# Vector-engine rework in the decoder: shorter reciprocal square root, next batch's norm moved earlier, attention outputs read directly from PSUM, two-pass output transposes, new logits bank

A Trainium2 kernel in raw Bass, reviewed for correctness before it was run.

## The reference

~~~python
import numpy as np
import jax
import jax.numpy as jnp
def _softmax(x, axis=-1):
    return jax.nn.softmax(x, axis=axis)
def _gelu(x):
    return jax.nn.gelu(x, approximate=True)
def _silu(x):
    return jax.nn.silu(x)
def _sigmoid(x):
    return jax.nn.sigmoid(x)
def _layernorm(x, axis=-1, eps=1e-05):
    m = jnp.mean(x, axis=axis, keepdims=True)
    v = jnp.var(x, axis=axis, keepdims=True)
    return (x - m) / jnp.sqrt(v + eps)
def _scatter_add(tgt, idx, src, axis=0):
    return tgt.at[idx].add(src)
def _segment_sum(src, seg, n):
    return jax.ops.segment_sum(src, seg, n)
kernel_name = 'mk_decoder_preln_d1_seqx_r4_4f6002'
def setup_inputs(seed: int=0):
    np.random.seed(seed)
    _w = jnp.asarray
    def _rec_inputs():
        import jax
        import jax.numpy as jnp
        _rk = jax.random.key(seed)
        x = 7.22e-05 + 1 * jax.random.normal(jax.random.fold_in(_rk, 1), (4, 512, 256), jnp.float32)
        _lenS = 512 - jax.random.randint(jax.random.fold_in(_rk, 7), (4,), 0, max(1, 512 // 4) + 1, jnp.int32)
        _lenS2 = 64 - jax.random.randint(jax.random.fold_in(_rk, 8), (4,), 0, max(1, 64 // 4) + 1, jnp.int32)
        _ctx_1024P = jax.random.normal(jax.random.fold_in(_rk, 11), (4, 16, 256), jnp.float32)
        _ctx_1024c = jax.random.dirichlet(jax.random.fold_in(_rk, 511), 0.3 * jnp.ones((16,), jnp.float32), (4, 64))
        _ctx_1024t = jnp.einsum('bsk,bkd->bsd', _ctx_1024c, _ctx_1024P)
        _ctx_1024t = _ctx_1024t * jax.lax.rsqrt(jnp.mean(jnp.square(_ctx_1024t)) + 1e-12) * 0.953939
        ctx_1024 = 4.13588e-05 + 0.999923 * (_ctx_1024t + 0.3 * jax.random.normal(jax.random.fold_in(_rk, 611), (4, 64, 256), jnp.float32))
        return (x, ctx_1024)
    x, ctx_1024 = _rec_inputs()
    def _L0_attn_setup():
        import jax, jax.numpy as jnp
        import numpy as np
        NUM_HEADS = 16
        WINDOW = 32
        HIDDEN = 256
        HEAD_DIM = HIDDEN // NUM_HEADS
        key = jax.random.key(seed)
        ks = jax.random.split(key, 9)
        B, S, H = (2, 512, HIDDEN)
        s = 0.02
        return {'hidden_states': jax.random.normal(ks[0], (B, S, H), jnp.float32), 'Wq': jax.random.normal(ks[1], (H, H), jnp.float32) * s, 'bq': jnp.zeros((H,), jnp.float32), 'Wk': jax.random.normal(ks[2], (H, H), jnp.float32) * s, 'bk': jnp.zeros((H,), jnp.float32), 'Wv': jax.random.normal(ks[3], (H, H), jnp.float32) * s, 'bv': jnp.zeros((H,), jnp.float32), 'Wo': jax.random.normal(ks[4], (H, H), jnp.float32) * s, 'bo': jnp.zeros((H,), jnp.float32)}
    _L0_attn_all = _L0_attn_setup()
    _L0_attn_in = {k: v for k, v in _L0_attn_all.items() if k in ('Wq', 'bq', 'Wk', 'bk', 'Wv', 'bv', 'Wo', 'bo')}
    del _L0_attn_all
    def _L0_xattn_setup():
        import jax, jax.numpy as jnp
        import numpy as np
        HEADS = 16
        EMBED = 256
        HEAD_DIM = EMBED // HEADS
        key = jax.random.key(seed)
        ks = jax.random.split(key, 11)
        B, S, E = (4, 512, EMBED)
        s = 1.0 / np.sqrt(E)
        return {'query': jax.random.normal(ks[0], (B, S, E), jnp.float32), 'key': jax.random.normal(ks[1], (B, S, E), jnp.float32), 'value': jax.random.normal(ks[2], (B, S, E), jnp.float32), 'Wq': jax.random.normal(ks[3], (E, E), jnp.float32) * s, 'bq': jax.random.normal(ks[4], (E,), jnp.float32) * s, 'Wk': jax.random.normal(ks[5], (E, E), jnp.float32) * s, 'bk': jax.random.normal(ks[6], (E,), jnp.float32) * s, 'Wv': jax.random.normal(ks[7], (E, E), jnp.float32) * s, 'bv': jax.random.normal(ks[8], (E,), jnp.float32) * s, 'Wo': jax.random.normal(ks[9], (E, E), jnp.float32) * s, 'bo': jax.random.normal(ks[10], (E,), jnp.float32) * s}
    _L0_xattn_all = _L0_xattn_setup()
    _L0_xattn_in = {k: v for k, v in _L0_xattn_all.items() if k in ('Wq', 'bq', 'Wk', 'bk', 'Wv', 'bv', 'Wo', 'bo')}
    del _L0_xattn_all
    def _L0_ffn_setup():
        import jax, jax.numpy as jnp
        import numpy as np
        H = 256
        I = 512
        E = 32
        B, S = (4, 512)
        def _grouped_mm(a, w, group_sizes):
            return jax.lax.ragged_dot(a, w, group_sizes)
        def _swiglu(x, gw, uw, dw):
            return jax.nn.silu(x @ gw) * (x @ uw) @ dw
        key = jax.random.key(seed)
        ks = jax.random.split(key, 8)
        scale = 0.02
        inp = {'hidden_states': jax.random.normal(ks[0], (B, S, H), dtype=jnp.float32), 'gate_w': jax.random.normal(ks[1], (H, E), dtype=jnp.float32) * scale, 'shared_gate_w': jax.random.normal(ks[2], (H, I), dtype=jnp.float32) * scale, 'shared_up_w': jax.random.normal(ks[3], (H, I), dtype=jnp.float32) * scale, 'shared_down_w': jax.random.normal(ks[4], (I, H), dtype=jnp.float32) * scale, 'routed_gate_w': jax.random.normal(ks[5], (E, H, I), dtype=jnp.float32) * scale, 'routed_up_w': jax.random.normal(ks[6], (E, H, I), dtype=jnp.float32) * scale, 'routed_down_w': jax.random.normal(ks[7], (E, I, H), dtype=jnp.float32) * scale}
        return inp
    _L0_ffn_all = _L0_ffn_setup()
    _L0_ffn_in = {k: v for k, v in _L0_ffn_all.items() if k in ('gate_w', 'shared_gate_w', 'shared_up_w', 'shared_down_w', 'routed_gate_w', 'routed_up_w', 'routed_down_w')}
    del _L0_ffn_all
    return {'x': x, 'ctx_1024': ctx_1024, 'L0_attn_Wq': _L0_attn_in['Wq'], 'L0_attn_bq': _L0_attn_in['bq'], 'L0_attn_Wk': _L0_attn_in['Wk'], 'L0_attn_bk': _L0_attn_in['bk'], 'L0_attn_Wv': _L0_attn_in['Wv'], 'L0_attn_bv': _L0_attn_in['bv'], 'L0_attn_Wo': _L0_attn_in['Wo'], 'L0_attn_bo': _L0_attn_in['bo'], 'L0_xattn_Wq': _L0_xattn_in['Wq'], 'L0_xattn_bq': _L0_xattn_in['bq'], 'L0_xattn_Wk': _L0_xattn_in['Wk'], 'L0_xattn_bk': _L0_xattn_in['bk'], 'L0_xattn_Wv': _L0_xattn_in['Wv'], 'L0_xattn_bv': _L0_xattn_in['bv'], 'L0_xattn_Wo': _L0_xattn_in['Wo'], 'L0_xattn_bo': _L0_xattn_in['bo'], 'L0_ffn_gate_w': _L0_ffn_in['gate_w'], 'L0_ffn_shared_gate_w': _L0_ffn_in['shared_gate_w'], 'L0_ffn_shared_up_w': _L0_ffn_in['shared_up_w'], 'L0_ffn_shared_down_w': _L0_ffn_in['shared_down_w'], 'L0_ffn_routed_gate_w': _L0_ffn_in['routed_gate_w'], 'L0_ffn_routed_up_w': _L0_ffn_in['routed_up_w'], 'L0_ffn_routed_down_w': _L0_ffn_in['routed_down_w']}
def reference(x, ctx_1024, L0_attn_Wq, L0_attn_bq, L0_attn_Wk, L0_attn_bk, L0_attn_Wv, L0_attn_bv, L0_attn_Wo, L0_attn_bo, L0_xattn_Wq, L0_xattn_bq, L0_xattn_Wk, L0_xattn_bk, L0_xattn_Wv, L0_xattn_bv, L0_xattn_Wo, L0_xattn_bo, L0_ffn_gate_w, L0_ffn_shared_gate_w, L0_ffn_shared_up_w, L0_ffn_shared_down_w, L0_ffn_routed_gate_w, L0_ffn_routed_up_w, L0_ffn_routed_down_w):
    import jax
    import jax.numpy as jnp
    def _L0_attn_ref(hidden_states, Wq, bq, Wk, bk, Wv, bv, Wo, bo):
        import jax, jax.numpy as jnp
        import numpy as np
        NUM_HEADS = 16
        WINDOW = 32
        HIDDEN = 256
        HEAD_DIM = HIDDEN // NUM_HEADS
        B, S, H = hidden_states.shape
        scale = jnp.sqrt(jnp.asarray(HEAD_DIM, hidden_states.dtype))
        q = (hidden_states @ Wq.T + bq).reshape(B, S, NUM_HEADS, HEAD_DIM)
        k = (hidden_states @ Wk.T + bk).reshape(B, S, NUM_HEADS, HEAD_DIM)
        v = (hidden_states @ Wv.T + bv).reshape(B, S, NUM_HEADS, HEAD_DIM)
        scores = jnp.einsum('bihd,bjhd->bhij', q, k) / scale
        blk = jnp.arange(S) // WINDOW
        allowed = blk[:, None] >= blk[None, :]
        scores = jnp.where(allowed, scores, jnp.zeros((), scores.dtype))
        probs = jax.nn.softmax(scores, axis=-1)
        ctx = jnp.einsum('bhij,bjhd->bihd', probs, v).reshape(B, S, H)
        return ctx @ Wo.T + bo
    def _L0_xattn_ref(query, key, value, Wq, bq, Wk, bk, Wv, bv, Wo, bo):
        import jax, jax.numpy as jnp
        import numpy as np
        HEADS = 16
        EMBED = 256
        HEAD_DIM = EMBED // HEADS
        B, Sq, E = query.shape
        Sk = key.shape[1]
        H, D = (HEADS, HEAD_DIM)
        q = (query @ Wq.T + bq).reshape(B, Sq, H, D)
        k = (key @ Wk.T + bk).reshape(B, Sk, H, D)
        v = (value @ Wv.T + bv).reshape(B, Sk, H, D)
        scores = jnp.einsum('bqhd,bkhd->bhqk', q, k) / np.sqrt(D).astype(jnp.float32)
        attn = jax.nn.softmax(scores, axis=-1)
        out = jnp.einsum('bhqk,bkhd->bqhd', attn, v).reshape(B, Sq, E)
        return out @ Wo.T + bo
    def _L0_ffn_ref(hidden_states, gate_w, shared_gate_w, shared_up_w, shared_down_w, routed_gate_w, routed_up_w, routed_down_w):
        import jax, jax.numpy as jnp
        import numpy as np
        H = 256
        I = 512
        E = 32
        B, S = (4, 512)
        def _grouped_mm(a, w, group_sizes):
            return jax.lax.ragged_dot(a, w, group_sizes)
        def _swiglu(x, gw, uw, dw):
            return jax.nn.silu(x @ gw) * (x @ uw) @ dw
        b, s, h = hidden_states.shape
        x = hidden_states.reshape(-1, h)
        shared_out = _swiglu(x, shared_gate_w, shared_up_w, shared_down_w)
        logits = x @ gate_w
        topk_ids = jnp.argmax(logits, axis=-1)
        topk_val = jnp.max(logits, axis=-1)
        scores = jax.nn.sigmoid(topk_val)[:, None]
        xs = x * scores
        tokens_per_expert = jnp.zeros((E,), jnp.int32).at[topk_ids].add(1)
        order = jnp.argsort(topk_ids)
        sorted_x = xs[order]
        g = _grouped_mm(sorted_x, routed_gate_w, tokens_per_expert)
        u = _grouped_mm(sorted_x, routed_up_w, tokens_per_expert)
        d = _grouped_mm(jax.nn.silu(g) * u, routed_down_w, tokens_per_expert)
        inv = jnp.argsort(order)
        routed_out = d[inv]
        return (shared_out + routed_out).reshape(b, s, h)
    x = x + _L0_attn_ref(_layernorm(x, axis=-1), L0_attn_Wq, L0_attn_bq, L0_attn_Wk, L0_attn_bk, L0_attn_Wv, L0_attn_bv, L0_attn_Wo, L0_attn_bo)
    x = x + _L0_xattn_ref(_layernorm(x, axis=-1), ctx_1024, ctx_1024, L0_xattn_Wq, L0_xattn_bq, L0_xattn_Wk, L0_xattn_bk, L0_xattn_Wv, L0_xattn_bv, L0_xattn_Wo, L0_xattn_bo)
    x = x + _L0_ffn_ref(_layernorm(x, axis=-1), L0_ffn_gate_w, L0_ffn_shared_gate_w, L0_ffn_shared_up_w, L0_ffn_shared_down_w, L0_ffn_routed_gate_w, L0_ffn_routed_up_w, L0_ffn_routed_down_w)
    return x
_drawn_inputs = setup_inputs
def setup_inputs(seed=0):
    import zlib
    import numpy as np
    out = dict(_drawn_inputs(seed))
    spreads = {'L0_attn_bq': (0.0, 0.8),
     'L0_attn_bk': (0.0, 0.8),
     'L0_attn_bv': (0.0, 0.291),
     'L0_attn_bo': (0.0, 0.1)}
    factors = {'L0_attn_Wq': 8.0,
     'L0_attn_Wk': 8.0,
     'L0_attn_Wv': 8.0,
     'L0_xattn_bq': 4.054,
     'L0_xattn_bk': 8.0,
     'L0_ffn_gate_w': 6.394,
     'L0_ffn_shared_gate_w': 2.78,
     'L0_ffn_shared_up_w': 2.75,
     'L0_ffn_shared_down_w': 2.728,
     'L0_ffn_routed_gate_w': 6.528,
     'L0_ffn_routed_up_w': 6.495,
     'L0_ffn_routed_down_w': 6.504}
    for name, (base, spread) in spreads.items():
        noise = np.random.default_rng([zlib.crc32(name.encode()), seed]).standard_normal(out[name].shape)
        drawn = base * np.exp(spread * noise) if base else spread * noise
        out[name] = jnp.asarray(drawn.astype(out[name].dtype))
    for name, factor in factors.items():
        out[name] = (out[name] * factor).astype(out[name].dtype)
    return out
~~~

## The kernel before

This version passed the check below.

Parts that the change does not touch are left out, as marked.

~~~python
from contextlib import ExitStack, nullcontext
import numpy as np
import concourse.bass as bass
from concourse import mybir
ALU = mybir.AluOpType
ACT = mybir.ActivationFunctionType
AX = mybir.AxisListType
F32 = mybir.dt.float32
F32R = mybir.dt.float32r
BF16 = mybir.dt.bfloat16
I32 = mybir.dt.int32
U32 = mybir.dt.uint32
P = 128
B, S, H = 4, 512, 256
HEADS, D = 16, 16
SC = 64
EXPERTS, INNER = 32, 512
QT = S // P
TILES = B * QT
HC = H // P
IC = INNER // P
GROUPS = HEADS // 4
PAIRS = HEADS // 2
OVER = TILES - 1
CHUNKS = TILES
COLUMNS = CHUNKS * EXPERTS
DEPTH = 8
RING = 4
EPS = 1e-5
SCALE = D ** -0.5
BIG = 1e30
STEPS_PER_BATCH = 61
VCONSTS = 14
CONSTS = 18
NOBODY = 2 * B * S
RSQRT_MAGIC = 0x5F3759DF
WIDTH = D + 1
VROW = HEADS * WIDTH
WCOLS = {"qkv": (HC, 3 * H), "o": (HC, H), "xq": (HC, H), "xkv": (HC, 2 * H), "xo": (HC, H),
         "gu": (HC, 2 * INNER), "dn": (IC, H), "gate": (HC, P)}
WORDER = ("xkv", "qkv", "gu", "o", "xq", "xo", "gate", "dn")
GPSIMD_SPLITS = ("gu", "dn")
WPARTS = {"qkv": ((0, H, SCALE), (H, 3 * H, 1.0)), "xq": ((0, H, SCALE),)}
BCOLS = {"qkv": 3 * H, "o": H, "xq": H, "xkv": 2 * H, "xo": H}
class Bank:
    def __init__(self, tile, ready, done):
        self.tile, self.ready, self.done, self.order = tile, ready, done, {}
    def free(self, key, b):
        return b * len(self.order) + (self.order[key] + 1)
    def filled(self, key, b):
        return b * len(self.order) + (self.order[key] + 1)
    def emptied(self, key, b):
        return b * len(self.order) + (self.order[key] + 2)
    def cleared(self, b):
        return b * len(self.order) + 1
def projection_jobs():
    order = [("xT", 1, 0), ("xT", 1, 1), ("qk", 0), ("v", 0), ("qk", 1), ("v", 1), ("xT", 1, 2), ("xT", 1, 3)]
    for t in range(QT):
        if t == QT - 1:
# ... lines 60 to 64 left out
def output_steps():
    return [("o2", 0), ("o2", 1), ("pr", 0), ("o2", 2), ("pr", 1), ("o2", 3), ("pr", 2), ("pr", 3)]
def output_jobs(s):
    jobs = [("oT", s, t) for t in range(QT)] + [(k, s, t) for k, t in output_steps()]
    return [("ctxT",), *jobs, ("ctxkv",)] if s == 1 else jobs
CROSS = [("x", 0), ("x", 1), ("j", 0), ("p", 0), ("x", 2), ("p", 1), ("x", 3), ("c", 0), ("k", 0), ("p", 2), ("c", 1), ("m", 0),
# ... lines 71 to 81 left out
EXPJOBS = [[(0, 0)], [(1, 0), (3, 3 * P)], [(2, 0)]]
EXPCOLS = [4 * P, 4 * P, 2 * P]
PBASE = [0, 4 * P, 8 * P]
KTCOL = {0: 0, 1: 4 * P, 3: 7 * P, 2: 8 * P}
PCOLS = 10 * P
KTORDER = [0, 1, 3, 2]
def build_decoder(nc, x, ctx_in, weights, biases, experts_w, rows, table, out):
    with ExitStack() as stack:
        memory = {"next": -(-nc.sbuf_base // 32) * 32}
        offset = {}
        def sb(name, shape, dt=F32, over=None, skip=0):
            size = int(np.prod(shape[1:])) * (2 if dt == BF16 else 4)
            if over is None:
# ... lines 95 to 99 left out
        def sem(name):
            return stack.enter_context(nc.semaphore(name))
# ... lines 102 to 209 left out
        for name, shape in {"e15": (EXPERTS, OVER), "cum": (EXPERTS, EXPERTS), "nov": (EXPERTS,), "end": (EXPERTS,),
                            "o15": (OVER, EXPERTS), "n15": (OVER, EXPERTS), "oe": (OVER,), "on": (OVER,),
                            "oc": (OVER,)}.items():
            n = shape[0] * (shape[1] if len(shape) > 1 else 1)
            v = big[:, at:at + n]
            place[name] = v if len(shape) == 1 else v.rearrange("p (a b) -> p a b", a=shape[0])
            at += n
        assert at <= QT * HEADS * 64
        def bank(name):
            tile = stack.enter_context(nc.psum_tensor(name, [P, 512], F32))
            return Bank(tile, sem(name + "_ready"), sem(name + "_done"))
        misc = [bank(f"misc{i}") for i in range(2)]
        smax = [bank(f"smax{i}") for i in range(2)]
        sexp = [bank(f"sexp{i}") for i in range(3)]
        pv = bank("pv")
        BANK = {}
        def put(banks, keys):
            for i, key in enumerate(keys):
                k = banks[i % len(banks)]
                BANK[key] = k
                k.order[key] = len(k.order)
        every = [*misc, *smax, *sexp]
        put([*sexp, *misc], projection_jobs())
        put(smax, [j for g in range(GROUPS) for j in max_jobs(g)])
        put(sexp, [("sc", g, j, h) for g in range(GROUPS) for j in range(3) for h in range(4)])
        put(misc, [("suf", 1), ("suf", 0)] + [("qA", g, k) for g in range(GROUPS) for k in range(2)])
        put([pv], [("pv", g) for g in range(GROUPS)])
        put(every, output_jobs(1) + cross_jobs())
        put([*smax, *sexp], [("sc2", p) for p in range(PAIRS)])
        put(misc, [("pv2", g) for g in range(GROUPS)])
        put(every, output_jobs(2) + [("xT", 3, t) for t in range(QT)] + [("lg",)])
        put(smax, [("gate", c) for c in range(IC)])
        put(sexp, [("up", c) for c in range(IC)])
        put(misc, [("lgT",), ("rank",)])
        put([*misc, *sexp[1:]], [("dn", t) for t in range(QT)])
        in_bias = sem("in_bias")
        bias_scaled = sem("bias_scaled")
        in_w = {n: sem("in_w_" + n) for n in WORDER}
        in_x = sem("in_x")
        in_ctx = sem("in_ctx")
        consts_made = sem("consts_made")
        vconsts_made = sem("vconsts_made")
        w_high = sem("w_high")
        w_low = sem("w_low")
        gu_low = sem("gu_low")
        normed = sem("normed")
        xt_high = sem("xt_high")
        stats_made = sem("stats_made")
        dve_step = sem("dve_step")
        ctx_high = sem("ctx_high")
        ctxv_put = sem("ctxv_put")
        cka_high = sem("cka_high")
# ... lines 262 to 365 left out
        def _(pool):
            pool.memset(ones[:, :], 1.0).then_inc(consts_made, 1)
            pool.memset(ident[:, :], 0.0).then_inc(consts_made, 1)
            pool.memset(zero_floor[:, :, :], 0.0).then_inc(consts_made, 1)
            pool.memset(later_b[:, :], 0.0).then_inc(consts_made, 1)
# ... lines 371 to 402 left out
            with pool.Fori(0, B) as b:
# ... lines 404 to 427 left out
                for n, other in ((1, vb[:, 3, 0:VROW]), (0, vsum[:, 1, :])):
# ... lines 429 to 433 left out
                    else:
                        pool.wait_ge(vsum_made, b * 2 + 1)
                    pool.tensor_tensor(vsum[:, n, :], vb[:, n + 1, 0:VROW], other, ALU.add).then_inc(vsum_made, 1)
                for g in range(GROUPS):
                    for n, kt in enumerate(KTORDER):
# ... lines 439 to 448 left out
                for t in range(QT):
                    pool.tensor_tensor(x1[:, t, :], x1[:, t, :], bs["o"], ALU.add).then_inc(xb_made, 1)
                for t in range(QT):
                    key = ("pr", 1, t)
                    pool.wait_ge(BANK[key].done, BANK[key].emptied(key, b))
                    pool.tensor_tensor(x2[:, t, :], x1[:, t, :], bs["xo"], ALU.add).then_inc(xb_made, 1)
                k = BANK["ctxkc",]
                pool.wait_ge(k.done, k.emptied(("ctxkc",), b))
                pool.sem_inc(passed, 1)
                for k in range(2):
                    pool.tensor_tensor(kxc[:, k, :, :], kcx[:, k, :].unsqueeze(1).broadcast_to([P, 8, SC]),
                                       head_mask[:, :].unsqueeze(2).broadcast_to([P, 8, SC]), ALU.mult).then_inc(kxc_made, 1)
                pool.wait_ge(cka_high, b + 1)
                pool.sem_inc(passed, 1)
# ... lines 463 to 472 left out
                for t in range(QT):
                    pool.indirect_dma_start(out=table.rearrange("p (s o) -> (p s) o", o=1),
                                            out_offset=bass.IndirectOffsetOnAxis(ap=slot_i[:, t:t + 1].bitcast(U32), axis=0),
                                            in_=tokens[:, t:t + 1], in_offset=None).then_inc(table_put, 16)
                pool.wait_ge(table_put, b * 16 * QT + 16 * QT)
                pool.sem_inc(slots_used, 1)
# ... lines 479 to 520 left out
        def _(act):
# ... lines 522 to 532 left out
            with act.Fori(0, B) as b:
# ... lines 534 to 540 left out
                def qa_high(t, key, q):
                    act.wait_ge(BANK[key].done, BANK[key].emptied(key, b))
                    act.activation(qa[:, t, :, 0:2 * D].rearrange("p h (a d) -> p h a d", a=2),
                                   q.rearrange("p (h d) -> p h d", d=D).unsqueeze(2)
                                   .broadcast_to([P, HEADS, 2, D]), ACT.Copy).then_inc(q_high, 1)
                xt_part(1, 0)
                xt_part(1, 1)
                def ka_high(t):
# ... lines 549 to 556 left out
                    act.activation(ka[:, :, :].rearrange("p h (a d) -> p h a d", a=4)[:, :, 0:4:2, :],
                                   self_qk[t % 2][:, H:2 * H].rearrange("p (h d) -> p h d", d=D).unsqueeze(2)
                                   .broadcast_to([P, HEADS, 2, D]), ACT.Copy).then_inc(k_high, 1)
                def put_keys(t):
                    key = ("kA", t, 0)
# ... lines 562 to 597 left out
                for g in range(GROUPS):
# ... lines 599 to 603 left out
                    for j in range(3):
                        if g > 0:
                            act.wait_ge(pv_read, b * 4 * GROUPS + 4 * (g - 1) + [1, 3, 4][j])
                        for h in range(4):
                            key = ("sc", g, j, h)
# ... lines 609 to 639 left out
                def put_context():
                    k = BANK["ctxkv",]
                    act.wait_ge(k.done, k.emptied(("ctxkv",), b))
                    act.activation(cka[:, :, :].rearrange("p h (a d) -> p h a d", a=4)[:, :, 0:4:2, :],
                                   ckv[0:SC, 0:H].rearrange("p (h d) -> p h d", d=D).unsqueeze(2)
                                   .broadcast_to([SC, HEADS, 2, D]), ACT.Copy).then_inc(cka_high, 1)
                    for a in range(2):
                        ins = act.activation(vx[64 * a:64 * a + 64, :, a, 0:D],
# ... lines 648 to 697 left out
            def tanh_e(k, n):
                act.wait_ge(e_g, n)
                act.activation(the[:, :], gate_bank[k].tile[:, :], ACT.Tanh, scale=0.5).then_inc(e_th, 1)
            with act.Fori(0, EXPERTS // 2) as i:
                for k in range(2):
# ... lines 703 to 713 left out
        def _(dve):
# ... lines 715 to 722 left out
            for t in range(QT):
                dve.memset(vb[:, t, 0:VROW].rearrange("p (h d) -> p h d", d=WIDTH)[:, :, D:D + 1], 1.0)\
                    .then_inc(vconsts_made, 1)
            dve.memset(nobody[:, :], NOBODY).then_inc(vconsts_made, 1)
            dve.memset(ones_b[:, :], 1.0).then_inc(vconsts_made, 1)
            dve.memset(count[:, :], 0.0).then_inc(vconsts_made, 1)
            dve.wait_ge(consts_made, CONSTS)
            dve.tensor_copy(ident_b[:, :], ident[:, :]).then_inc(vconsts_made, 1)
            step = [0]
            def link(b, ins):
                step[0] += 1
                ins.then_inc(dve_step, 1)
                dve.wait_ge(dve_step, b * STEPS_PER_BATCH + step[0])
            def statistics(src, t):
                dve.bn_stats(stats[:, t, :], src[:, t, :]).then_inc(stats_made, 1)
            def layernorm(b, made):
                dve.wait_ge(stats_made, made)
                dve.sem_inc(passed, 1)
                for t in range(QT):
                    ins = dve.bn_aggr(mv[:, t, :], stats[:, t, :])
                link(b, ins)
                v, y, i, a, m = (nrm[:, n, :] for n in range(5))
                link(b, dve.tensor_scalar(v, mv[:, :, 1], EPS, None, ALU.add))
                link(b, dve.tensor_scalar(i.bitcast(I32), v.bitcast(I32), 1, None, ALU.logical_shift_right))
                link(b, dve.tensor_scalar(y.bitcast(I32), i.bitcast(I32), -1, RSQRT_MAGIC, ALU.mult, ALU.add))
                for _ in range(3):
                    link(b, dve.tensor_tensor(a, y, y, ALU.mult))
                    link(b, dve.scalar_tensor_tensor(out=m, in0=a, scalar=-0.5, in1=v, op0=ALU.mult, op1=ALU.mult))
                    link(b, dve.scalar_tensor_tensor(out=y, in0=m, scalar=1.5, in1=y, op0=ALU.add, op1=ALU.mult))
            def scale_rows(src, t):
                dve.tensor_scalar(xn[:, t % 2, :], src[:, t, :], mv[:, t, 0:1], nrm[:, 1, t:t + 1],
                                  ALU.subtract, ALU.mult).then_inc(normed, 1)
            def begin_batch(b, rows_in, made):
                dve.wait_ge(in_x, rows_in)
                dve.sem_inc(passed, 1)
                for t in range(QT):
                    statistics(x1, t)
                layernorm(b, made)
                scale_rows(x1, 0)
                scale_rows(x1, 1)
            begin_batch(0, 16, QT)
            first_steps = step[0]
            for name in WORDER:
                if name not in GPSIMD_SPLITS:
                    at, cols = w[name + "_flat"]
                    dve.wait_ge(w_high, WORDER.index(name) + 1)
                    for raw_, (high, low), scale in weight_parts(name):
                        if scale == 1.0:
                            ins = dve.tensor_tensor(low, raw_, high.bitcast(F32), ALU.subtract)
                        else:
                            ins = dve.scalar_tensor_tensor(out=low, in0=raw_, scalar=scale, in1=high.bitcast(F32),
                                                           op0=ALU.mult, op1=ALU.subtract)
                    ins.then_inc(w_low, 1)
            dve.wait_ge(in_bias, 16 * len(BCOLS))
            for v in (bs["qkv"][:, 0:H], bs["xq"]):
                dve.tensor_scalar(v, v, SCALE, None, ALU.mult).then_inc(bias_scaled, 1)
            dve.wait_ge(bias_scaled, 2)
            dve.wait_ge(table_set, 16)
            with dve.Fori(0, B) as b:
                def filled(key):
                    dve.wait_ge(BANK[key].ready, BANK[key].filled(key, b))
                    return BANK[key].tile
                def normalise(s, src, t):
                    if t >= 2:
                        key = ("xT", s, t - 2)
                        dve.wait_ge(BANK[key].ready, BANK[key].filled(key, b))
                    scale_rows(src, t)
                def xt_part(s, t):
                    key = ("xT", s, t)
                    ps = filled(key)
                    dve.wait_ge(xt_high, b * 3 * QT + (s - 1) * QT + t + 1)
# ... lines 794 to 849 left out
                def pv_out(key, g):
                    if key[0] == "pv":
                        dve.wait_ge(pv_read, b * 4 * GROUPS + 4 * (g + 1))
                    else:
                        filled(key)
                    dve.tensor_copy(ots[:, g, :], BANK[key].tile[:, :]).then_inc(BANK[key].done, 1)
                def heads(v):
                    return v.rearrange("p (h d) -> p h d", h=HEADS)
                maxima(0)
                for g in range(GROUPS):
                    if g + 1 < GROUPS:
                        mask_keys(g + 1)
                    key = ("qA", g, 1)
                    ps = filled(key)
                    dve.tensor_copy(qat[:, 2 * g + 1, :], ps[:, :]).then_inc(BANK[key].done, 1)
                    if g > 0:
                        pv_out(("pv", g - 1), g - 1)
                    if g + 1 < GROUPS:
                        maxima(g + 1)
                dve.wait_ge(shift_put, b * GROUPS + GROUPS)
                dve.tensor_scalar(emi[:, :, :], qa[:, :, :, 48].bitcast(F32), 0.0, None, ALU.min).then_inc(emi_made, 1)
                for t in range(QT):
                    key = ("suf", t)
                    dve.wait_ge(BANK[key].done, BANK[key].emptied(key, b))
                dve.wait_ge(em_made, b + 1)
                dve.tensor_tensor(sufs.rearrange("p t (h d) -> p (t h) d", d=WIDTH),
                                  sufs.rearrange("p t (h d) -> p (t h) d", d=WIDTH),
                                  em.rearrange("p t h -> p (t h)").unsqueeze(2).broadcast_to([P, QT * HEADS, WIDTH]),
                                  ALU.mult).then_inc(sufs_made, 1)
                pv_out(("pv", GROUPS - 1), GROUPS - 1)
                def attention_out(s):
                    def normed_out(t):
                        key = ("oT", s, t)
                        if t > 0:
                            dve.wait_ge(o_made, b * 2 * QT + (s - 1) * QT + t)
                        ps = filled(key)
                        if s == 1:
                            if t == 0:
                                dve.wait_ge(sufs_made, b + 1)
                            dve.tensor_tensor(heads(num[:, :]), heads(ps[:, :])[:, :, 0:WIDTH], heads(sufs[:, t, :]), ALU.add)\
                                .then_inc(BANK[key].done, 1)
                        else:
                            dve.tensor_copy(heads(num[:, :]), heads(ps[:, :])[:, :, 0:WIDTH]).then_inc(BANK[key].done, 1)
                        dve.wait_ge(BANK[key].done, BANK[key].emptied(key, b))
                        link(b, dve.reciprocal(rec[:, :], heads(num[:, :])[:, :, D]))
                        dve.tensor_tensor(heads(o_all[:, t, :]), heads(num[:, :])[:, :, 0:D],
                                          rec[:, :].unsqueeze(2).broadcast_to([P, HEADS, D]), ALU.mult)\
                            .then_inc(o_made, 1)
                    if s == 1:
                        key = ("ctxT",)
                        ps = filled(key)
                        dve.wait_ge(ctx_high, b + 1)
                        for c in range(HC):
                            ins = dve.tensor_tensor(ctxt[:, 1, c, :, :], ps[:, c * SC:(c + 1) * SC].unsqueeze(1)
                                                    .broadcast_to([P, 2, SC]), ctxt[:, 0, c, :, :].bitcast(F32), ALU.subtract)
                        ins.then_inc(BANK[key].done, 1)
                    normed_out(0)
                    normed_out(1)
                    for k, t in output_steps():
                        key = (k, s, t)
                        ps = filled(key)
                        if k == "o2":
                            dve.wait_ge(o_high, b * 2 * QT + (s - 1) * QT + t + 1)
                            dve.tensor_tensor(ohl[:, t % 2, 1, :, :], ps[:, 0:H].rearrange("p (c n) -> p c n", c=HC),
                                              ohl[:, t % 2, 0, :, :].bitcast(F32), ALU.subtract).then_inc(BANK[key].done, 1)
                            if t + 2 < QT:
                                normed_out(t + 2)
                        else:
                            dve.wait_ge(xb_made, b * 2 * QT + (s - 1) * QT + t + 1)
                            xo = (x1, x2)[s - 1]
                            dve.tensor_tensor(xo[:, t, :], ps[:, 0:H], xo[:, t, :], ALU.add).then_inc(BANK[key].done, 1)
                            if t > 0:
                                before = ("pr", s, t - 1)
# ... lines 923 to 931 left out
                ps = filled(key)
                dve.tensor_tensor(ckv[:, :], ps[:, :], bs["xkv"], ALU.add).then_inc(BANK[key].done, 1)
                for k, t in CROSS:
                    if k == "x":
# ... lines 936 to 938 left out
                    elif k == "p":
                        key = ("q2", t)
                        ps = filled(key)
                        dve.tensor_tensor(cross_q[t], ps[:, 0:H], bs["xq"], ALU.add).then_inc(BANK[key].done, 1)
                    elif k == "k":
                        key = ("ctxkA",)
# ... lines 945 to 966 left out
                def find_experts():
# ... lines 968 to 981 left out
                    for t in range(QT):
                        dve.tensor_scalar(row[:, t, 0:H], x2[:, t, :], mv[:, t, 0:1], nrm[:, 2, t:t + 1],
                                          ALU.subtract, ALU.mult).then_inc(row_made, 1)
                def find_ranks():
                    key = ("rank",)
# ... lines 987 to 990 left out
                    dve.tensor_tensor(count[:, :], count[:, :], ps[:, QT * EXPERTS:(QT + 1) * EXPERTS], ALU.add)\
                        .then_inc(BANK[key].done, 1)
                    link(b, dve.tensor_tensor(ranks[:, :, :], ranks[:, :, :], onehot[:, :, :], ALU.mult))
                    link(b, dve.tensor_reduce(rank, ranks[:, :, :], AX.X, ALU.add))
                def find_slots():
                    link(b, dve.tensor_tensor(reached[:, :, :], rank.unsqueeze(2).broadcast_to([P, QT, OVER]),
                                           steps128[:, :].unsqueeze(1).broadcast_to([P, QT, OVER]), ALU.is_ge))
                    link(b, dve.tensor_reduce(chunk, reached[:, :, :], AX.X, ALU.add))
                    link(b, dve.scalar_tensor_tensor(out=at_, in0=rank, scalar=float(COLUMNS), in1=most, op0=ALU.mult, op1=ALU.subtract))
                    link(b, dve.scalar_tensor_tensor(out=slot_f, in0=chunk, scalar=float(EXPERTS - P * COLUMNS), in1=at_,
                                                  op0=ALU.mult, op1=ALU.add))
                    dve.wait_ge(slots_used, b + 1)
                    link(b, dve.tensor_scalar(slot_i[:, :], slot_f, float(EXPERTS), None, ALU.add))
                    link(b, dve.tensor_scalar(tokens[:, :], tokens[:, :], S, None, ALU.add))
                    dve.sem_inc(slots_made, 1)
                for c in range(IC):
                    key = ("gate", c)
                    ps = filled(key)
                    dve.wait_ge(tanh_made, b * IC + c + 1)
                    if c > 0:
                        dve.wait_ge(BANK["up", c - 1].done, BANK["up", c - 1].emptied(("up", c - 1), b))
                    dve.scalar_tensor_tensor(out=gated[:, :], in0=th[:, c % 2, :], scalar=1.0, in1=ps[:, :],
                                             op0=ALU.add, op1=ALU.mult).then_inc(BANK[key].done, 1)
                    dve.wait_ge(BANK[key].done, BANK[key].emptied(key, b))
                    key = ("up", c)
                    ps = filled(key)
                    if c >= 2:
                        dve.wait_ge(hid_low, b * IC + c - 1)
                    dve.scalar_tensor_tensor(out=hid[:, c % 2, :], in0=gated[:, :], scalar=0.5, in1=ps[:, :],
                                             op0=ALU.mult, op1=ALU.mult).then_inc(BANK[key].done, 1)
                    if c == 0:
                        find_experts()
                    elif c == 2:
                        find_ranks()
                find_slots()
                with dve.If(b < B - 1):
                    begin_batch(b, b * 16 + 32, b * 3 * QT + 4 * QT)
                for t in range(QT):
                    key = ("dn", t)
                    ps = filled(key)
                    dve.tensor_tensor(row[:, t, H:2 * H], ps[:, 0:H], x2[:, t, :], ALU.add)\
                        .then_inc(BANK[key].done, 1)
            assert step[0] - first_steps == STEPS_PER_BATCH, step[0] - first_steps
            dve.memset(gath[:, :, :], 0.0).then_inc(zeroed, 1)
            base = B * STEPS_PER_BATCH
            n2 = [0]
            def link2(ins):
                n2[0] += 1
                ins.then_inc(dve_step, 1)
                dve.wait_ge(dve_step, base + n2[0])
            link2(dve.tensor_tensor(place["e15"], count[:, :].unsqueeze(2).broadcast_to([P, EXPERTS, OVER]),
                                    steps128[:, :].unsqueeze(1).broadcast_to([P, EXPERTS, OVER]), ALU.is_gt))
            link2(dve.tensor_reduce(place["nov"], place["e15"], AX.X, ALU.add))
            link2(dve.tensor_tensor(place["cum"], place["nov"].unsqueeze(1).broadcast_to([P, EXPERTS, EXPERTS]), upto[:, :, :], ALU.mult))
            link2(dve.tensor_reduce(place["end"], place["cum"], AX.X, ALU.add))
            link2(dve.tensor_copy(ctl_i[0:1, 0:1], place["end"][0:1, EXPERTS - 1:EXPERTS]))
            link2(dve.tensor_tensor(place["o15"][0:1, :, :], place["end"][0:1, :].unsqueeze(1).broadcast_to([1, OVER, EXPERTS]),
                                    ovn[0:1, :].unsqueeze(2).broadcast_to([1, OVER, EXPERTS]), ALU.is_le))
            link2(dve.tensor_reduce(place["oe"][0:1, :], place["o15"][0:1, :, :], AX.X, ALU.add))
            link2(dve.tensor_scalar(ctl_i[0:1, 1:1 + OVER], place["oe"][0:1, :], float(EXPERTS - 1), None, ALU.min))
            link2(dve.tensor_tensor(place["n15"][0:1, :, :], place["o15"][0:1, :, :],
                                    place["nov"][0:1, :].unsqueeze(1).broadcast_to([1, OVER, EXPERTS]), ALU.mult))
            link2(dve.tensor_reduce(place["on"][0:1, :], place["n15"][0:1, :, :], AX.X, ALU.add))
            link2(dve.tensor_tensor(place["on"][0:1, :], ovn[0:1, :], place["on"][0:1, :], ALU.subtract))
            link2(dve.scalar_tensor_tensor(out=place["oc"][0:1, :], in0=place["on"][0:1, :], scalar=float(EXPERTS),
                                           in1=place["oe"][0:1, :], op0=ALU.mult, op1=ALU.add))
            dve.tensor_scalar(ctl_i[0:1, 1 + TILES:1 + TILES + OVER], place["oc"][0:1, :], float(EXPERTS), float(COLUMNS - 1),
                              ALU.add, ALU.min).then_inc(ctl_made, 1)
            dve.wait_ge(ctl_made, 1)
            def load_x(u, n):
                dve.wait_ge(e_t, n)
                dve.tensor_copy(xe[:, u % 2, :], misc[u % 2].tile[:, 0:H]).then_inc(e_x, 1)
            def gate(u, n):
                dve.wait_ge(e_th, n)
                dve.wait_ge(e_h, n + 1)
                dve.scalar_tensor_tensor(out=ge[:, :], in0=the[:, :], scalar=1.0, in1=gate_bank[u % 2].tile[:, :],
                                         op0=ALU.add, op1=ALU.mult).then_inc(e_gd, 1)
                dve.wait_ge(e_gd, n + 1)
                dve.wait_ge(e_u, n)
                dve.scalar_tensor_tensor(out=he[:, u % 2, :], in0=ge[:, :], scalar=0.5, in1=up_bank[u % 2].tile[:, :],
                                         op0=ALU.mult, op1=ALU.mult).then_inc(e_h, 1)
            def finish(u, n, before):
                dve.wait_ge(e_y, n)
# ... lines 1074 to 1106 left out
        def _(pe):
# ... lines 1108 to 1114 left out
            def has(name):
                if name in GPSIMD_SPLITS:
                    pe.wait_ge(gu_low, GPSIMD_SPLITS.index(name) + 1)
                else:
                    pe.wait_ge(w_low, [n for n in WORDER if n not in GPSIMD_SPLITS].index(name) + 1)
            pe.wait_ge(consts_made, CONSTS - 1)
            pe.wait_ge(vconsts_made, VCONSTS)
            with pe.Fori(0, B) as b:
                def free(key):
                    pe.wait_ge(BANK[key].done, BANK[key].free(key, b))
                    return BANK[key].tile
                def emptied(*keys, then=None):
                    for n, key in enumerate(keys):
                        if all(BANK[k] is not BANK[key] for k in (*keys[n + 1:], *([then] if then else []))):
                            pe.wait_ge(BANK[key].done, BANK[key].emptied(key, b))
                def xT(s, t):
                    key = ("xT", s, t)
                    ps = free(key)
# ... lines 1133 to 1209 left out
                def weigh(g, n):
                    kt = KTORDER[n]
                    key = ("pv", g)
                    if n == 0:
                        free(key)
                    pe.wait_ge(masked, b * 4 * GROUPS + 4 * g + n + 1)
                    for h in range(4):
                        hh = 4 * g + h
# ... lines 1218 to 1227 left out
                pe.wait_ge(q_low, b * 2 * QT + QT)
                for g in range(GROUPS):
                    pe.wait_ge(shift_put, b * GROUPS + g + 1)
                    for j in range(2):
                        key = ("qA", g, j)
                        ps = free(key)
                        for t in range(QT):
                            h = 4 * g + 2 * j
                            ins = pe.transpose(ps[:, t * P:(t + 1) * P],
                                               qa[:, t, h:h + 2, :].rearrange("p a n -> p (a n)").bitcast(F32), ident[:, :])
                        ins.then_inc(BANK[key].ready, 1)
                    if g > 0:
                        weigh(g - 1, 2)
                        weigh(g - 1, 3)
                    keys = [("kA", QT - 1, half) for half in range(2)] if g == 0 else []
                    emptied(*keys, ("qA", g, 0), ("qA", g, 1), then=("sc", g, 0, 0))
                    ahead = max_jobs(g + 1) if g + 1 < GROUPS else []
                    if ahead:
                        pe.wait_ge(km_made, b * 2 * (GROUPS - 1) + 2 * (g + 1))
                    for n in range(12):
                        score(g, n // 4, n % 4)
                        if n < len(ahead):
                            maximum(ahead[n])
                        if n == 8:
                            weigh(g, 0)
                    weigh(g, 1)
                weigh(GROUPS - 1, 2)
                weigh(GROUPS - 1, 3)
                def attention_out(s, name):
                    emptied(*(("pv" if s == 1 else "pv2", g) for g in range(GROUPS)), then=("oT", s, 0))
                    for t in range(QT):
                        key = ("oT", s, t)
                        ps = free(key)
                        for g in range(GROUPS):
                            ins = pe.transpose(ps[:, g * P:(g + 1) * P], ots[:, g, t * P:(t + 1) * P], ident[:, :])
                        ins.then_inc(BANK[key].ready, 1)
                    for k, t in output_steps():
                        key = (k, s, t)
                        if k == "o2":
                            ps = free(key)
                            pe.wait_ge(o_made, b * 2 * QT + (s - 1) * QT + t + 1)
                            for c in range(HC):
                                ins = pe.transpose(ps[:, c * P:(c + 1) * P], o_all[:, t, c * P:(c + 1) * P], ident[:, :])
                            ins.then_inc(BANK[key].ready, 1)
                        else:
                            emptied(("o2", s, t), then=key)
                            if t == 0:
                                has(name)
                            ps = free(key)
                            product(ps[:, 0:H], lambda a, c: ohl[:, t % 2, a, c, :], lambda a, c: w[name][:, a, c, :], HC)\
                                .then_inc(BANK[key].ready, 1)
                key = ("ctxT",)
                ps = free(key)
                pe.wait_ge(in_ctx, 16 * b + 16)
                pe.sem_inc(passed, 1)
                for c in range(HC):
                    ins = pe.transpose(ps[:, c * SC:(c + 1) * SC], ctxr[:, c * P:(c + 1) * P], ident[0:SC, 0:SC])
                ins.then_inc(BANK[key].ready, 1)
                attention_out(1, "o")
                emptied(("ctxT",), then=("ctxkv",))
                has("xkv")
                key = ("ctxkv",)
                ps = free(key)
                product(ps[:, :], lambda a, c: ctxt[:, a, c, :, :].rearrange("p a n -> p (a n)"),
                        lambda a, c: w["xkv"][:, a, c, :], HC).then_inc(BANK[key].ready, 1)
                def transpose_q(t):
                    emptied(("q2", t), then=("c2", t))
                    key = ("c2", t)
                    ps = free(key)
# ... lines 1297 to 1473 left out
def kernel(**inputs):
# ... lines 1475 to 1501 left out
    aps = {k: nc.dram_tensor(f"in_{k}", v.shape, _mybir.dt.from_np(v.dtype), kind="ExternalInput").ap()
           for k, v in arrays.items()}
    rows = nc.dram_tensor("rows", (B * S, 2 * H), F32, kind="Internal").ap()
    table = nc.dram_tensor("table", (P, COLUMNS), I32, kind="Internal").ap()
    out = nc.dram_tensor("out", (B * S, H), F32, kind="ExternalOutput").ap()
# ... lines 1507 to 1511 left out
~~~

## The change

The change shortens the Vector engine's serial chain in each batch. The reciprocal square root becomes one third-order step plus one Newton step, and cross-attention normalises straight from PSUM without a copy. The next batch's statistics and layernorm are issued earlier, ahead of the routing-slot arithmetic, so that TensorE can start the next batch sooner. TensorE transposes the first three head groups before it waits for the last, and the logits move to another bank so that the first gate product need not wait for them.

~~~diff
--- before.py
+++ after.py
@@ -28,9 +28,9 @@
 RING = 4
 EPS = 1e-5
 SCALE = D ** -0.5
 BIG = 1e30
-STEPS_PER_BATCH = 61
+STEPS_PER_BATCH = 55
 VCONSTS = 14
 CONSTS = 18
 NOBODY = 2 * B * S
 RSQRT_MAGIC = 0x5F3759DF
@@ -236,9 +236,10 @@
         put([pv], [("pv", g) for g in range(GROUPS)])
         put(every, output_jobs(1) + cross_jobs())
         put([*smax, *sexp], [("sc2", p) for p in range(PAIRS)])
         put(misc, [("pv2", g) for g in range(GROUPS)])
-        put(every, output_jobs(2) + [("xT", 3, t) for t in range(QT)] + [("lg",)])
+        put(every, output_jobs(2) + [("xT", 3, t) for t in range(QT)])
+        put([sexp[2]], [("lg",)])
         put(smax, [("gate", c) for c in range(IC)])
         put(sexp, [("up", c) for c in range(IC)])
         put(misc, [("lgT",), ("rank",)])
         put([*misc, *sexp[1:]], [("dn", t) for t in range(QT)])
@@ -744,24 +745,30 @@
                 v, y, i, a, m = (nrm[:, n, :] for n in range(5))
                 link(b, dve.tensor_scalar(v, mv[:, :, 1], EPS, None, ALU.add))
                 link(b, dve.tensor_scalar(i.bitcast(I32), v.bitcast(I32), 1, None, ALU.logical_shift_right))
                 link(b, dve.tensor_scalar(y.bitcast(I32), i.bitcast(I32), -1, RSQRT_MAGIC, ALU.mult, ALU.add))
-                for _ in range(3):
-                    link(b, dve.tensor_tensor(a, y, y, ALU.mult))
-                    link(b, dve.scalar_tensor_tensor(out=m, in0=a, scalar=-0.5, in1=v, op0=ALU.mult, op1=ALU.mult))
-                    link(b, dve.scalar_tensor_tensor(out=y, in0=m, scalar=1.5, in1=y, op0=ALU.add, op1=ALU.mult))
+                f = 3.0 / 8.0
+                link(b, dve.tensor_tensor(a, y, y, ALU.mult))
+                link(b, dve.tensor_tensor(m, a, v, ALU.mult))
+                link(b, dve.scalar_tensor_tensor(out=a, in0=m, scalar=-10.0 / 3.0, in1=m, op0=ALU.add, op1=ALU.mult))
+                link(b, dve.scalar_tensor_tensor(out=y, in0=a, scalar=5.0, in1=y, op0=ALU.add, op1=ALU.mult))
+                link(b, dve.tensor_tensor(a, y, y, ALU.mult))
+                link(b, dve.scalar_tensor_tensor(out=m, in0=a, scalar=-0.5 * f ** 3, in1=v, op0=ALU.mult, op1=ALU.mult))
+                link(b, dve.scalar_tensor_tensor(out=y, in0=m, scalar=1.5 * f, in1=y, op0=ALU.add, op1=ALU.mult))
             def scale_rows(src, t):
                 dve.tensor_scalar(xn[:, t % 2, :], src[:, t, :], mv[:, t, 0:1], nrm[:, 1, t:t + 1],
                                   ALU.subtract, ALU.mult).then_inc(normed, 1)
-            def begin_batch(b, rows_in, made):
+            def begin_statistics(rows_in):
                 dve.wait_ge(in_x, rows_in)
                 dve.sem_inc(passed, 1)
                 for t in range(QT):
                     statistics(x1, t)
+            def begin_batch(b, made):
                 layernorm(b, made)
                 scale_rows(x1, 0)
                 scale_rows(x1, 1)
-            begin_batch(0, 16, QT)
+            begin_statistics(16)
+            begin_batch(0, QT)
             first_steps = step[0]
             for name in WORDER:
                 if name not in GPSIMD_SPLITS:
                     at, cols = w[name + "_flat"]
@@ -887,15 +894,19 @@
                             if t == 0:
                                 dve.wait_ge(sufs_made, b + 1)
                             dve.tensor_tensor(heads(num[:, :]), heads(ps[:, :])[:, :, 0:WIDTH], heads(sufs[:, t, :]), ALU.add)\
                                 .then_inc(BANK[key].done, 1)
+                            dve.wait_ge(BANK[key].done, BANK[key].emptied(key, b))
+                            total = heads(num[:, :])
                         else:
-                            dve.tensor_copy(heads(num[:, :]), heads(ps[:, :])[:, :, 0:WIDTH]).then_inc(BANK[key].done, 1)
-                        dve.wait_ge(BANK[key].done, BANK[key].emptied(key, b))
-                        link(b, dve.reciprocal(rec[:, :], heads(num[:, :])[:, :, D]))
-                        dve.tensor_tensor(heads(o_all[:, t, :]), heads(num[:, :])[:, :, 0:D],
-                                          rec[:, :].unsqueeze(2).broadcast_to([P, HEADS, D]), ALU.mult)\
-                            .then_inc(o_made, 1)
+                            total = heads(ps[:, :])
+                        link(b, dve.reciprocal(rec[:, :], total[:, :, D]))
+                        ins = dve.tensor_tensor(heads(o_all[:, t, :]), total[:, :, 0:D],
+                                                rec[:, :].unsqueeze(2).broadcast_to([P, HEADS, D]), ALU.mult)
+                        ins.then_inc(o_made, 1)
+                        if s == 2:
+                            dve.wait_ge(o_made, b * 2 * QT + QT + t + 1)
+                            dve.sem_inc(BANK[key].done, 1)
                     if s == 1:
                         key = ("ctxT",)
                         ps = filled(key)
                         dve.wait_ge(ctx_high, b + 1)
@@ -1019,13 +1030,16 @@
                     dve.scalar_tensor_tensor(out=hid[:, c % 2, :], in0=gated[:, :], scalar=0.5, in1=ps[:, :],
                                              op0=ALU.mult, op1=ALU.mult).then_inc(BANK[key].done, 1)
                     if c == 0:
                         find_experts()
+                    elif c == 1:
+                        with dve.If(b < B - 1):
+                            begin_statistics(b * 16 + 32)
                     elif c == 2:
                         find_ranks()
+                with dve.If(b < B - 1):
+                    begin_batch(b, b * 3 * QT + 4 * QT)
                 find_slots()
-                with dve.If(b < B - 1):
-                    begin_batch(b, b * 16 + 32, b * 3 * QT + 4 * QT)
                 for t in range(QT):
                     key = ("dn", t)
                     ps = filled(key)
                     dve.tensor_tensor(row[:, t, H:2 * H], ps[:, 0:H], x2[:, t, :], ALU.add)\
@@ -1253,15 +1267,18 @@
                     weigh(g, 1)
                 weigh(GROUPS - 1, 2)
                 weigh(GROUPS - 1, 3)
                 def attention_out(s, name):
-                    emptied(*(("pv" if s == 1 else "pv2", g) for g in range(GROUPS)), then=("oT", s, 0))
-                    for t in range(QT):
-                        key = ("oT", s, t)
-                        ps = free(key)
-                        for g in range(GROUPS):
-                            ins = pe.transpose(ps[:, g * P:(g + 1) * P], ots[:, g, t * P:(t + 1) * P], ident[:, :])
-                        ins.then_inc(BANK[key].ready, 1)
+                    name_ = "pv" if s == 1 else "pv2"
+                    for groups in (range(GROUPS - 1), (GROUPS - 1,)):
+                        emptied(*((name_, g) for g in groups), then=("oT", s, 0) if 0 in groups else None)
+                        for t in range(QT):
+                            key = ("oT", s, t)
+                            ps = free(key) if 0 in groups else BANK[key].tile
+                            for g in groups:
+                                ins = pe.transpose(ps[:, g * P:(g + 1) * P], ots[:, g, t * P:(t + 1) * P], ident[:, :])
+                            if 0 not in groups:
+                                ins.then_inc(BANK[key].ready, 1)
                     for k, t in output_steps():
                         key = (k, s, t)
                         if k == "o2":
                             ps = free(key)
~~~

## The check

The check is the build for the chip, then a run in the instruction-level simulator with its race detector on. The run must end, and the outputs must be finite and agree with the reference within bounds. The ways it can end:

A. it passes
B. a data race: two accesses to the same memory (SBUF, PSUM or DRAM) that nothing orders, a PSUM bank conflict among them
C. a semaphore race: a wait that different increments can meet, or an increment or clear that is not ordered with a wait and can change what the wait sees
D. deadlock or hang: instructions wait on each other for ever, whether the build finds the cycle, the simulator stops, or the run times out
E. NaN or inf turns up in an output or on the way
F. wrong values: finite, but they differ from the reference by more than the check allows
G. a read of memory that was never written or still holds another tile's data, or an access out of bounds
H. the build refuses the kernel: no space, an operand or instruction that the hardware rules do not allow, or a check of the builder such as low-precision accumulation
I. the chip stops the program with an error

## The review, before the run

**`dve_step` across the moved `dve.If` (least trusted).** `link` does `step[0] += 1`, increments `dve_step` by one, then waits for `b * STEPS_PER_BATCH + step[0]`. `step[0]` is a Python counter that advances while the code is built, so links under `dve.If(b < B - 1)` count whether or not the branch runs.

Layernorm now has 1 + 3 + 7 = 11 links, against 13 before. Three layernorms per batch save 6, so 61 becomes 55 and the build assertion holds. The prologue's `begin_batch(0, QT)` gives `first_steps` = 11.

A trip has 55 links:
- 38 come before the branch, with `step[0]` from 12 to 49.
- 11 are in `begin_batch`, from 50 to 60.
- 6 are in `find_slots`, from 61 to 66.

Trips 0 to 2 take the branch. Trip `b` starts at 11 + 55b, so every wait matches the value its own increment produces.

Trip 3 starts at 11 + 165 = 176 and reaches 214 after its 38 links. The branch is skipped because `b < B - 1` is false, and there is no else arm that adds 11. The first link in `find_slots` raises the semaphore to 215 and waits for 165 + 61 = 226. The only increments of `dve_step` visible are these links on the same engine, which is now blocked.

The old order avoided this. `find_slots()` stood before the branch, so the skipped links were the last of the trip. The shortfall equalled `first_steps`, which is why `base = B * STEPS_PER_BATCH` was right after the loop. That final total still balances, and so does the assertion, so neither shows the gap inside trip 3. Pool then waits for `slots_made`, and the expert phase is never reached.

**`stats` and `stats_made`.** Statistics at `c == 1` and the layernorm after `c == 3` are under the same condition. The wait `b * 3 * QT + 4 * QT` equals QT + 3·QT·b + 2·QT + QT. `stats` was last read by a linked `bn_aggr`. No later `stats_made` wait follows the skipped trip.

**`mv` and `nrm`.** `find_experts` reads them for `row` at `c == 0`. `begin_batch` overwrites them after the linked `find_ranks`, so the order is kept. Whether `rank` or `most` overlays them is not visible; they appear to be separate storage.

**Next `x1`.** The wait on `in_x` for `b * 16 + 32` comes earlier now. Pool has consumed `x1` into `x2` by then, so the load should not depend on later Vector work.

**Cross-attention from PSUM.** `heads(ps[:, :])` gives 16 × 32, so columns 0:D and D are the right ones. Each Vector instruction has one PSUM tensor input. The bank is released by `dve.sem_inc(BANK[key].done, 1)` after a wait for `o_made` at `b * 2 * QT + QT + t + 1`, which the multiply raises. There is still one `done` increment per fill. `rec` is protected by the existing `o_made` wait for `t > 0`.

**Two-pass transposes.** `free` runs only in the pass holding group 0, and `ready` rises once per bank in the second pass. For `s == 2`, `oT` 1 shares `misc[1]` with `pv2` 3, so its `free` waits for that drain. `pv2` 3 should already be issued and its drain needs no `oT`, so only overlap is lost. Transposes overwrite disjoint columns.

**`lg` on `sexp[2]`.** That bank's order is job 6, `xT` 3 1, `lg`, `up` 2, `dn` 3. The old bank order already placed `lg` before `gate` 0, so TensorE's order agrees. Counts come from `len(order)`.

**Numerics.** The first step gives y(m² − 10m/3 + 5), which is the refined value divided by 3/8. The second step folds in `f` and `f ** 3` correctly. A starting error near 3.4% falls to about 1e-4 and then about 1.5e-8.

Chances: A 3%, B 2%, C 2%, D 90%, E 0.5%, F 1.5%, G 0.5%, H 0.4%, I 0.1%.

Forecast: D

## The result

The version deadlocked.

~~~text
DeadlockException: Deadlock detected!
simulate(): machine quiescent with 7 timeline(s) still parked — deadlock:
  core 0 I-1748: parked on SemWait { wait: SyncWait { sync_type: semaphore, id: 190, ant_name: Some("e_g"), wait_mode: sem_ge_reg, wait_value: None, wait_reg: Some("Activation_tmp_1744") }, receive_overhead_ns: 8 }
  core 0 I-1750: parked on DeviceAcquire { device: Engine { engine: Activation, component: WAIT_STAGE }, role: OTHER, parts: DeviceParts { mask: 65535, mode: 0 } }
  core 0 I-175: parked on SemWait { wait: SyncWait { sync_type: semaphore, id: 101, ant_name: Some("misc0_done"), wait_mode: sem_ge_reg, wait_value: None, wait_reg: Some("SP_tmp_172") }, receive_overhead_ns: 0 }
  core 0 I-2744: parked on SemWait { wait: SyncWait { sync_type: semaphore, id: 136, ant_name: Some("dve_step"), wait_mode: sem_ge_reg, wait_value: None, wait_reg: Some("DVE_tmp_2741") }, receive_overhead_ns: 7 }
  core 0 I-2746: parked on DeviceAcquire { device: Engine { engine: DVE, component: WAIT_STAGE }, role: OTHER, parts: DeviceParts { mask: 65535, mode: 0 } }
  core 0 I-4596: parked on SemWait { wait: SyncWait { sync_type: semaphore, id: 101, ant_name: Some("misc0_done"), wait_mode: sem_ge_imm, wait_value: Some(97), wait_reg: None }, receive_overhead_ns: 12 }
  core 0 I-791: parked on SemWait { wait: SyncWait { sync_type: semaphore, id: 166, ant_name: Some("slots_made"), wait_mode: sem_ge_reg, wait_value: None, wait_reg: Some("Pool_tmp_757") }, receive_overhead_ns: 8 }
  Core 0: DVE waits for an instruction of its own.
  The program has branches, so an instruction said to be still to come may never run.
  Core 0: DVE is stuck at I-2744 (TensorReduce, kernel.py:1009): dve_step (Sem136) is 215 and must be >= 226. DVE I-2182 (Reciprocal, kernel.py:902) adds 1 on each pass of its loop, and DVE is stuck in that loop at I-2744; 66 more instructions would add to it.
  Core 0: SP is stuck at I-175 (EventSemaphore, just before kernel.py:334): misc0_done (Sem101) is 96 and must be >= 97. DVE I-1909 (TensorTensor, kernel.py:819) adds 1 on each pass of its loop, and DVE is stuck in that loop at I-2744; 11 more instructions would add to it.
  Core 0: ACT is stuck at I-1748 (Activation, kernel.py:701): e_g (Sem190) is 0 and must be >= 1. PE I-4613 (Matmult, kernel.py:1448) would add 1, but comes 14 instructions after I-4596, where PE is stuck; 25 more instructions would add to it.
[cut]
~~~

## The repair

A later version passed the same check. Against the failing version:

~~~diff
--- before.py
+++ after.py
@@ -1032,27 +1032,29 @@
                     if c == 0:
                         find_experts()
                     elif c == 1:
                         with dve.If(b < B - 1):
                             begin_statistics(b * 16 + 32)
                     elif c == 2:
                         find_ranks()
                 with dve.If(b < B - 1):
                     begin_batch(b, b * 3 * QT + 4 * QT)
+                with dve.If(b > B - 2):
+                    dve.sem_inc(dve_step, first_steps)
                 find_slots()
                 for t in range(QT):
                     key = ("dn", t)
                     ps = filled(key)
                     dve.tensor_tensor(row[:, t, H:2 * H], ps[:, 0:H], x2[:, t, :], ALU.add)\
                         .then_inc(BANK[key].done, 1)
             assert step[0] - first_steps == STEPS_PER_BATCH, step[0] - first_steps
             dve.memset(gath[:, :, :], 0.0).then_inc(zeroed, 1)
-            base = B * STEPS_PER_BATCH
+            base = B * STEPS_PER_BATCH + first_steps
             n2 = [0]
             def link2(ins):
                 n2[0] += 1
                 ins.then_inc(dve_step, 1)
                 dve.wait_ge(dve_step, base + n2[0])
             link2(dve.tensor_tensor(place["e15"], count[:, :].unsqueeze(2).broadcast_to([P, EXPERTS, OVER]),
                                     steps128[:, :].unsqueeze(1).broadcast_to([P, EXPERTS, OVER]), ALU.is_gt))
             link2(dve.tensor_reduce(place["nov"], place["e15"], AX.X, ALU.add))
             link2(dve.tensor_tensor(place["cum"], place["nov"].unsqueeze(1).broadcast_to([P, EXPERTS, EXPERTS]), upto[:, :, :], ALU.mult))
~~~

## Which parts matter

Each of these was run through the same check:

- only the part of the repair at lines 1041 to 1041 (from `find_slots()`) of the failing version: failed with a data race ("RaceCondition: Single-core race (core 0) / READ(big_118) without proper synchronization with prior op WRITE(big_118) which is DVE instruction #1002, but this READ is only synchronized with DVE instructions through #996. / Prior Instruction I-2782 : DVE TensorTensor out=[dt.float32@big_118_set:[[4096, 128], [1, 480]]] in=[dt.float32@count_83_set:[[32, 128], [1, 32], [0, 15]], dt.float32@steps128_97_set:[[15, 128], [0, 32], [1, 15]]] op=AluOpType.is_gt  update:S[dve_step]++1")
- only the part of the repair at lines 1049 to 1049 (from `base = B * STEPS_PER_BATCH`) of the failing version: deadlocked, as before

## Why

**The fault.** `link` counts steps in Python while the code is built (`step[0] += 1`), but the semaphore `dve_step` rises only when an instruction runs. Eleven links now stand inside a branch that one trip skips, and `find_slots()`, with six more links, stands after that branch:

- `with dve.If(b < B - 1):` / `begin_batch(b, b * 3 * QT + 4 * QT)`
- `find_slots()`

**The arithmetic.** `layernorm` has 11 links, so `first_steps` is 11. A trip has 55: 38 before the branch (`step[0]` 12 to 49), 11 inside it (50 to 60) and 6 in `find_slots` (61 to 66). On trips 0 to 2 every wait equals the value that its own increment produces.

Trip 3 starts at 11 + 3 × 55 = 176 and stands at 214 when it reaches the branch. `b < B - 1` is false, so nothing adds the 11. The first link of `find_slots`, the `is_ge` compare, raises the semaphore to 215. Its wait asks for 3 × 55 + 61 = 226.

The tool reports these numbers: "dve_step (Sem136) is 215 and must be >= 226". With steps 12 to 66 in a trip, 226 fits only b = 3 and step 61. The stuck instruction is a `TensorReduce` because the wait follows the compare in the code and holds up the next instruction, the reduce into `chunk`.

**Who waits for whom.** In Vector-engine order come the skipped block, the compare, the wait, and then the reduce with every other remaining increment of `dve_step`. The wait can be met only by instructions behind it on its own engine; the tool says "DVE waits for an instruction of its own."

The others follow. Pool waits for `slots_made`, which is raised at the end of `find_slots`. SP and TensorE wait for `misc0_done` to go from 96 to 97, apparently the drain of `("dn", 0)`, which comes after `find_slots()`. ScalarE waits for `e_g`, which needs TensorE.

**Why the old order passed.** There the skipped links were the last of the trip. No later wait in the loop used the count, and the shortfall of one prologue cancelled against `base = B * STEPS_PER_BATCH`. In the failing version that total would still balance: 176 + 38 + 6 = 220 = 4 × 55.

**The repair.** `dve.sem_inc(dve_step, first_steps)` under `dve.If(b > B - 2)` supplies the missing 11 on the last trip: 214 becomes 225, and the compare's increment makes 226. Every earlier link has been waited for by then, so the added count covers no unfinished work. This cures the count.

The loop now ends at 11 + 4 × 55 = 231, so `base` must grow by 11 as well. The runs of parts agree:

- With the increment alone, the first `link2` wait asks for 221 while the semaphore already stands at 231. The `nov` reduce is not held for the `e15` write, which is the reported race on `big_118`.
- With the `base` line alone, the kernel deadlocks as before, since that code comes after the stuck wait.

This repair needs both parts. The reciprocal square root, the PSUM reads, the two-pass transposes, the `lg` bank and `begin_statistics` at `c == 1` stay unchanged in the passing version and did not cause the fault.

Putting `find_slots()` back before the branch should also remove the deadlock (not run). Some of the 38 links lie in lines left out; their number follows from the build assertion and matches the tool's 215.

## On a chip

It would hang a chip too: nothing that can still run raises `dve_step`, so the Vector engine would never pass the wait. This rests on the code and on the Trainium skill page "Debugging Trainium Hangs", which gives an unsatisfiable set of semaphore waits as a cause of kernel hangs; no chip run is shown.

## The review in hindsight

The review was right, and it chose the right letter. The deciding step was to notice that "links under `dve.If(b < B - 1)` count whether or not the branch runs" and then to carry real values into the last trip: "The first link in `find_slots` raises the semaphore to 215 and waits for 165 + 61 = 226." Those are the two values that the tool printed.

It also saw why the build assertion and the final total gave no warning, and why the old order had been safe. Its check of the other hunks agrees with the later version, which passed with them unchanged.

One small statement is too broad: "the expert phase is never reached". ScalarE had left its batch loop and was parked in `tanh_e` on `e_g`, which belongs to the expert phase. Pool, SP and TensorE were held by the rest of `find_slots` or by the drains after it. This does not alter the cause.

## What to carry to other kernels

When a semaphore's expected value comes from a counter kept while the code is built, count it separately for every trip on which a conditional block is skipped. Moving code from before such a block to after it can break waits even though the per-trip total and the value after the loop both still balance. If code is added to supply the missing count on those trips, check that all work counted before it has been waited for, and correct every later base that relied on the shortfall. Here, leaving that base alone turned the deadlock into a data race, because the later waits were already met.
